# Transformer stack with two attention layers, two expert mixtures and an LSTM

A Trainium2 kernel in raw Bass, and a series of changes to it. Each change is traced through the code, then its result is given.

The kernel keeps all 2048 tokens in `X` as 16 tiles of 128 rows and normalises them four times with `ln_pass`. DVE computes the statistics and the normalised tile, PE transposes it, and ACT copies it into `xnT`. Layer 0 is cross attention followed by a dense mixture of eight experts. Layer 1 combines two attention outputs into the gates of an LSTM, followed by a feed-forward block and a routed expert stage that scatters tokens through `slots_in`. Each engine runs its own instruction stream, with Python and `Fori` loops over tiles and two-way buffers picked by the parity `p`. Counting semaphores such as `ln_xn`, `v_ready` and `xo_ready` are the only order between engines, and the PSUM tensors `SC`, `PJ`, `PT` and `MI` are shared by the stages.

## The inputs

The reference program's inputs, by name, type and shape:

~~~text
x: float32 [32, 64, 128]
ctx_1024: float32 [32, 64, 128]
mask_Bx1x1xS2_ff0: float32 [32, 1, 1, 64]
L0_xattn_w_q: float32 [128, 128]
L0_xattn_b_q: float32 [128]
L0_xattn_w_k: float32 [128, 128]
L0_xattn_b_k: float32 [128]
L0_xattn_w_v: float32 [128, 128]
L0_xattn_b_v: float32 [128]
L0_xattn_w_o: float32 [128, 128]
L0_xattn_b_o: float32 [128]
L0_ffn_shared_gate: float32 [128, 352]
L0_ffn_shared_up: float32 [128, 352]
L0_ffn_shared_down: float32 [352, 128]
L0_ffn_routed_gate: float32 [7, 128, 352]
L0_ffn_routed_up: float32 [7, 128, 352]
L0_ffn_routed_down: float32 [7, 352, 128]
L0_ffn_Wr: float32 [128, 7]
L0_ffn_routing_bias: float32 [7]
L1_xattn_tgt_bias: float32 [1, 1, 64, 64]
L1_xattn_src_wq: float32 [128, 128]
L1_xattn_src_bq: float32 [128]
L1_xattn_src_wk: float32 [128, 128]
L1_xattn_src_bk: float32 [128]
L1_xattn_src_wv: float32 [128, 128]
L1_xattn_src_bv: float32 [128]
L1_xattn_src_wo: float32 [128, 128]
L1_xattn_src_bo: float32 [128]
L1_xattn_tgt_wq: float32 [128, 128]
L1_xattn_tgt_bq: float32 [128]
L1_xattn_tgt_wk: float32 [128, 128]
L1_xattn_tgt_bk: float32 [128]
L1_xattn_tgt_wv: float32 [128, 128]
L1_xattn_tgt_bv: float32 [128]
L1_xattn_tgt_wo: float32 [128, 128]
L1_xattn_tgt_bo: float32 [128]
L1_xattn_lstm_w: float32 [384, 512]
L1_xattn_lstm_b: float32 [512]
L1_xattn_ffn_w1: float32 [128, 512]
L1_xattn_ffn_b1: float32 [512]
L1_xattn_ffn_w2: float32 [512, 128]
L1_xattn_ffn_b2: float32 [128]
L1_ffn_wg: float32 [128, 8]
L1_ffn_w1: float32 [8, 128, 512]
L1_ffn_b1: float32 [8, 512]
L1_ffn_w2: float32 [8, 512, 128]
L1_ffn_b2: float32 [8, 128]
~~~

## The kernel

This version passes the check below. Parts that the changes do not touch are left out, as marked.

~~~python
from contextlib import ExitStack
import concourse.bass as bass
import numpy as np
from concourse import mybir
F32 = mybir.dt.float32
U32 = mybir.dt.uint32
I32 = mybir.dt.int32
ALU = mybir.AluOpType
ACT = mybir.ActivationFunctionType
AX = mybir.AxisListType
P = 128
D = 128
B, S = 32, 64
T = B * S
NT = T // P
H, DK = 16, 8
RG = 4
HR = H // RG
NC = H // 2
E0, HID = 8, 352
NR = E0 - 1
CH = [(0, 128), (128, 128), (256, 96)]
E1, DFF = 8, 512
NF = DFF // P
CAP = int(1.25 * T / E1)
SL = [(0, 128), (128, 128), (256, 64)]
NSLOT = E1 * CAP
NOWHERE = 65536.0
QSCALE = float(DK) ** -0.5
EPS = 1e-5
GRP = 4
WARM = 4
BURST = 20
WARM_LSTM = 4
NU0, NU1 = NT, 2 * NT
C_BQ, C_BK, C_BV = [0, 3, 6], [1, 4, 7], [2, 5, 8]
C_BO1, C_BO2 = 9, 10
C_LB, C_F1, C_B1 = 11, 15, 19
N_COLS = C_B1 + E1 * NF
def wait(eng, sem, value):
    if isinstance(value, int) and value <= 0:
        return
    eng.wait_ge(sem, value)
def steps(eng, n, step):
    step(0, 0)
    step(1, 1)
    if n > 4:
        with eng.Fori(1, n // 2 - 1) as g:
            step(2 * g, 0)
            step(2 * g + 1, 1)
    step(n - 2, 0)
    step(n - 1, 1)
def build(nc, io, out):
    with ExitStack() as ctx:
        def sb(name, shape, dt=F32):
            return ctx.enter_context(nc.sbuf_tensor(name, shape, dt))
        def psum(name, shape):
            return ctx.enter_context(nc.psum_tensor(name, shape, F32))
        def sem(name):
            return ctx.enter_context(nc.semaphore(name))
        slots_in = nc.dram_tensor("slots_in", (NSLOT, D), F32, kind="Internal").ap()
        slots_out = nc.dram_tensor("slots_out", (NSLOT, D), F32, kind="Internal").ap()
        X = sb("X", [P, NT, D])
        xnT = sb("xnT", [P, T])
        Hall = sb("Hall", [P, B, S])
        G = sb("G", [P, S, 4 * B])
        big = G[:, :, :].rearrange("p t g -> p (t g)")
        hT = [big[:, i * 1536:(i + 1) * 1536].rearrange("p (c t) -> p c t", c=3) for i in range(2)]
        sg = [big[:, 3072 + i * 512:3584 + i * 512] for i in range(2)]
        F1T = [big[:, i * 2048:(i + 1) * 2048].rearrange("p (c t) -> p c t", c=4) for i in range(2)]
        XN = big[:, 4096:6144].rearrange("p (i d) -> p i d", i=NT)
        gath = big[:, 6144:8192].rearrange("p (i d) -> p i d", i=NT)
        zeros = big[:, 0:NSLOT * D // P]
        warm = sb("warm", [P, 512], mybir.dt.bfloat16)
        xn = [sb(f"xn{i}", [P, D]) for i in range(2)]
        xs = [sb(f"xs{i}", [P, P]) for i in range(2)]
        st = sb("st", [P, NT, 6])
        mean = sb("mean", [P, NT])
        var = sb("var", [P, NT])
        guess = sb("guess", [P, NT], I32)
        rstd = sb("rstd", [P, NT])
        nw = sb("nw", [P, NT])
        kvs = [sb(f"kvs{i}", [P, P]) for i in range(2)]
        qT = [sb(f"qT{i}", [P, P]) for i in range(2)]
        kexp = [sb(f"kexp{i}", [P, HR, P]) for i in range(2)]
# ... lines 86 to 106 left out
        b2r = sb("b2r", [P, E1, D])
        msk = sb("msk", [P, NT, S])
        tb = sb("tb", [P, S])
        ident = sb("ident", [P, P])
        tri = sb("tri", [P, P])
        ones = sb("ones", [P, P])
        hm = sb("hm", [P, HR])
        small = sb("small", [P, NR * NR + 2 * E1])
        before = small[:, 0:NR * NR]
        rev = small[:, NR * NR:NR * NR + E1]
        ebase = small[:, NR * NR + E1:]
        lg = sb("lg", [P, NT, 8])
        ra = sb("ra", [P, NT, NR, NR])
        rbf = sb("rbf", [P, NT, NR, NR])
        r1 = sb("r1", [P, NT, 8])
        r2 = sb("r2", [P, NT, 8])
        r3 = sb("r3", [P, NT, 8])
        r4 = sb("r4", [P, NT, 8])
        r5 = sb("r5", [P, NT, 8])
        v1, v2, v3, v4, v5 = (sb(f"v{i}", [P, NT]) for i in range(1, 6))
        slot = sb("slot", [P, NT], U32)
        th = [sb(f"th{i}", [P, 4, B]) for i in range(2)]
        tc = [sb(f"tc{i}", [P, B]) for i in range(2)]
        c2 = [sb(f"c2{i}", [P, B]) for i in range(2)]
        la = [sb(f"la{i}", [P, B]) for i in range(2)]
        lb = [sb(f"lb{i}", [P, B]) for i in range(2)]
        h2 = [sb(f"h2{i}", [P, B]) for i in range(2)]
        xin = [sb(f"xin{i}", [P, 3, D]) for i in range(2)]
        xsT = [sb(f"xsT{i}", [P, CAP]) for i in range(2)]
        w1s = [sb(f"w1s{i}", [P, DFF]) for i in range(2)]
        w2s = [sb(f"w2s{i}", [P, NF, D]) for i in range(2)]
        hE = [sb(f"hE{i}", [P, NF, CAP]) for i in range(2)]
        yo = [sb(f"yo{i}", [P, 3, D]) for i in range(2)]
        SC = psum("SC", [P, RG, 512])
        PJ = psum("PJ", [P, 512])
        PT = psum("PT", [P, 2, 512])
        MI = psum("MI", [P, 512])
        TPB = [MI, PJ]
        names = """x_loaded consts_loaded attn_w_loaded moe0_w_loaded late_w_loaded zero_ready zero_stored
            prep_done prep_step
            ln_stats ln_newton ln_xn ln_transposed ln_evacuated logits_done logits_copied
            xn_kept
            proj_done q_ready kexp_ready v_ready scores_done biased_done max_done soft_done exp_done
            pt_done pt_copied pv_done recip_done norm_done ot_done ot_copied wo_done xo_ready resid_done
            ct_ready g_done g_copied kv_copied bo_added b2_added
            route_one route_step sig_ready route_done
            gu_done silu_done h_done down_done acc_done
            gates_done tanh_done ab_done c_done tc_done h_ready h_kept
            f_done relu_done f2_done f_added
            gate_step gexp_ready onehot_ready count_done slots_ready scattered
            xin_transposed xin_copied e1_done e1_relu_a e1_relu_v e2_done y_ready
            gath_zero gathered combined out_stored""".split()
        s = {n: sem(n) for n in names}
        kv_loaded = [sem(f"kv_loaded{i}") for i in range(2)]
        xin_loaded = [sem(f"xin_loaded{i}") for i in range(2)]
        y_stored = [sem(f"y_stored{i}") for i in range(2)]
        N_CONST, N_ATTN, N_MOE, N_LATE = 9, 1, 5, 9
        block = ctx.enter_context(nc.Block())
        @block.sync
        def _(sp):
            sp.dma_start(X[:, :, :], io["x"].rearrange("(i p) d -> p i d", p=P)).then_inc(s["x_loaded"], 16)
            for dst, src in ((ident, "ident"), (cols, "cols"), (hm, "hm"), (small, "small"), (rows, "rows"),
                             (rb, "rb"), (tri, "tri"), (wr, "wr"), (wg1, "wg1")):
                sp.dma_start(dst[:].rearrange("p a b -> p (a b)") if len(dst.shape) == 3 else dst[:, :],
                             io[src]).then_inc(s["consts_loaded"], 16)
            sp.dma_start(wat[:, :, :], io["wat"]).then_inc(s["attn_w_loaded"], 16)
            def ctx_tile(i, p):
                sp.dma_start(kvs[p][:, :], io["ctxT"][:, bass.ds(i * P, P)]).then_inc(kv_loaded[p], 16)
            def load0(n, p):
                wait(sp, s["proj_done"], n - 1)
                ctx_tile(n, p)
            load0(0, 0)
            load0(1, 1)
            sp.dma_start(wg[:, :, :], io["wg"]).then_inc(s["moe0_w_loaded"], 16)
            sp.dma_start(wu[:, :, :], io["wu"]).then_inc(s["moe0_w_loaded"], 16)
            for c in range(2):
                sp.dma_start(wd[:, :, c, :], io["wd"][:, c * P:c * P + P, :].rearrange("e p d -> p e d")
                             ).then_inc(s["moe0_w_loaded"], 16)
            sp.dma_start(wd[0:96, :, 2, :], io["wd"][:, 256:352, :].rearrange("e p d -> p e d")
                         ).then_inc(s["moe0_w_loaded"], 16)
            with sp.Fori(1, NU0 // 2) as g:
                load0(2 * g, 0)
                load0(2 * g + 1, 1)
            for dst, src in ((lw[:, :, :], io["lw"]), (f1[:, :], io["f1"]),
# ... lines 191 to 193 left out
                             (tb[0:64, :], io["tb"]), (tb[64:128, :], io["tb"]), (ones[:, :], io["ones"])):
                sp.dma_start(dst, src).then_inc(s["late_w_loaded"], 16)
            sp.wait_ge(s["zero_ready"], 1)
            sp.dma_start(slots_in.rearrange("(p r) d -> p (r d)", p=P), zeros).then_inc(s["zero_stored"], 16)
# ... lines 198 to 200 left out
            def store_expert(e, p):
                sp.wait_ge(s["y_ready"], e + 1)
                sp.dma_start(slots_out[bass.ds(e * CAP, 256), :].rearrange("(c p) d -> p c d", p=P),
                             yo[p][:, 0:2, :]).then_inc(y_stored[p], 16)
                sp.dma_start(slots_out[bass.ds(e * CAP + 256, 64), :], yo[p][0:64, 2, :]
                             ).then_inc(y_stored[p], 16)
            def load_expert(e, p):
# ... lines 208 to 210 left out
                rows_e = slots_in[bass.ds(e * CAP, CAP), :]
                sp.dma_start(w1s[p][:, :], io["e1w1"][bass.ds(e * P, P), :]).then_inc(xin_loaded[p], 16)
                sp.dma_start(w2s[p][:, :, :], io["e1w2"][bass.ds(e * DFF, DFF), :].rearrange(
                    "(c p) d -> p c d", p=P)).then_inc(xin_loaded[p], 16)
# ... lines 215 to 226 left out
        def _(pool):
            k = [0]
            def link(ins):
                k[0] += 1
                ins.then_inc(s["prep_step"], 1)
                pool.wait_ge(s["prep_step"], k[0])
# ... lines 233 to 240 left out
            pool.memset(h2[1][:, :], 0.0).then_inc(s["h_ready"], 1)
            pool.sem_inc(s["h_kept"], 2)
            pool.wait_ge(s["consts_loaded"], 16 * N_CONST)
            def scaled(ap, factor):
                link(pool.tensor_scalar(ap, ap, factor, None, ALU.mult))
            for a in range(3):
                scaled(cols[:, C_BQ[a]:C_BQ[a] + 1], QSCALE)
            link(pool.tensor_tensor(cols[:, C_BO1:C_BO1 + 1], cols[:, C_BO1:C_BO1 + 1], cols[:, C_BO2:C_BO2 + 1],
                                    ALU.add))
            scaled(cols[:, C_LB:C_LB + 1], 0.5)
            scaled(cols[:, C_LB + 2:C_LB + 4], 0.5)
            pool.sem_inc(s["prep_done"], 1)
            pool.wait_ge(s["ln_xn"], NT)
            pool.tensor_tensor(X[:, :, :], X[:, :, :], rows[:, 0:1, :].broadcast_to([P, NT, D]), ALU.add
                               ).then_inc(s["bo_added"], 1)
            pool.wait_ge(s["bo_added"], 1)
            def resid(n, p):
                pool.wait_ge(s["xo_ready"], n + 1)
                xt = X[:, bass.ds(n, 1), :].rearrange("p a d -> p (a d)")
                pool.tensor_tensor(xt, xo[p][:, :], xt, ALU.add).then_inc(s["resid_done"], 1)
            pool.sem_inc(s["resid_done"], 2)
            steps(pool, NU0, resid)
            pool.wait_ge(s["late_w_loaded"], 16 * N_LATE)
            scaled(lw[:, :, 0:P], 0.5)
            scaled(lw[:, :, 2 * P:4 * P], 0.5)
            scaled(lw[:, 2, :], 0.5)
            scaled(f1[:, :], 0.5)
            pool.sem_inc(s["prep_done"], 1)
            pool.wait_ge(s["ln_evacuated"], 3 * NT)
            with pool.Fori(0, NT) as i:
                wait(pool, s["proj_done"], NU0 + 2 * i)
                pool.tensor_copy(kvs[1][:, :], xnT[:, bass.ds(i * P, P)]).then_inc(s["kv_copied"], 1)
            pool.tensor_tensor(X[:, :, :], X[:, :, :], rows[:, 1:2, :].broadcast_to([P, NT, D]), ALU.add
                               ).then_inc(s["b2_added"], 1)
            with pool.Fori(0, S // 2) as g:
                for u in range(2):
                    t = 2 * g + u
                    pool.wait_ge(s["h_ready"], t + 2)
                    pool.tensor_copy(Hall[:, :, bass.ds(t, 1)], h2[u][:, :].unsqueeze(2)).then_inc(s["h_kept"], 1)
            pool.wait_ge(s["f_added"], GRP)
            pool.memset(gath, 0.0).then_inc(s["gath_zero"], 1)
            def keep(i, p):
                wait(pool, s["ln_xn"], 3 * NT + i + 1)
                pool.tensor_copy(XN[:, bass.ds(i, 1), :], xn[p][:, :].unsqueeze(1)).then_inc(s["xn_kept"], 1)
            steps(pool, NT, keep)
            pool.wait_ge(s["slots_ready"], 1)
            pool.wait_ge(s["zero_stored"], 16)
            pool.wait_ge(s["xn_kept"], NT)
            for i in range(NT):
                pool.indirect_dma_start(slots_in, bass.IndirectOffsetOnAxis(ap=slot[:, i:i + 1], axis=0),
# ... lines 291 to 301 left out
        def _(pe):
            pe.wait_ge(s["consts_loaded"], 16 * N_CONST)
            def ln_pass(r, w_logits):
                def step(i, p):
                    m = r * NT + i
                    wait(pe, s["ln_xn"], m + 1)
                    wait(pe, s["ln_evacuated"], m - 1)
                    pe.transpose(TPB[p][:, 0:P], xn[p][:, :], ident[:, :]).then_inc(s["ln_transposed"], 1)
                    if w_logits is not None:
                        k = (r // 2) * NT + i
                        wait(pe, s["ln_evacuated"], m + 1)
                        wait(pe, s["logits_copied"], k - 1)
                        pe.matmul(SC[:, p, 0:8], xs[p][:, :], w_logits, start=True, stop=True
                                  ).then_inc(s["logits_done"], 1)
                steps(pe, NT, step)
            def proj(a, n, i, p):
                if a == 0 or a == 1:
                    cnt = (NU0 // 2 + i + 1) if a == 1 else None
                    if a == 1:
                        pe.wait_ge(kv_loaded[0], 16 * cnt)
                    elif isinstance(n, int):
                        pe.wait_ge(kv_loaded[p], 16 * (n // 2 + 1))
                    else:
                        pe.wait_ge(kv_loaded[p], 8 * (n - p) + 16)
                else:
                    pe.wait_ge(s["kv_copied"], i + 1)
                wait(pe, s["v_ready"], n)
                if a == 2:
                    wait(pe, s["g_copied"], i - 1)
                keep_warm(PJ[:, :], WARM)
                xt = xnT[:, bass.ds(i * P, P)]
                pe.matmul(PJ[:, 0:P], wat[:, 4 * a, :], xt, start=True, stop=True)
                pe.matmul(PJ[:, P:2 * P], wat[:, 4 * a + 1, :], kvs[p][:, :], start=True, stop=True)
                for b in range(2):
                    for h in range(2):
                        last = pe.matmul(PJ[64 * h:64 * h + 64, (2 + b) * P:(3 + b) * P],
                                         kvs[p][:, S * b:S * b + S], wat[:, 4 * a + 2, :], start=True, stop=True)
                last.then_inc(s["proj_done"], 1)
            def keep_warm(bank, n):
                for _ in range(n):
                    pe.matmul(bank, warm[:, 0:P], warm[:, :], start=True, stop=True)
            def scores(n, p):
                pe.wait_ge(s["q_ready"], n + 1)
                pe.wait_ge(s["kexp_ready"], n + 1)
                wait(pe, s["soft_done"], n)
                for r in range(RG):
                    for b in range(2):
                        last = pe.matmul(SC[S * b:S * b + S, r, 0:HR * S], qT[p][32 * r:32 * r + 32, S * b:S * b + S],
                                         kexp[p][32 * r:32 * r + 32, :, S * b:S * b + S], start=True, stop=True)
                last.then_inc(s["scores_done"], 1)
            def probs_t(n, p):
                pe.wait_ge(s["exp_done"], n + 1)
                wait(pe, s["pt_copied"], n)
                for c in range(NC):
                    last = pe.transpose(PT[:, c // 4, (c % 4) * P:(c % 4) * P + P],
                                        sc[p][:, 2 * c:2 * c + 2, :], ident[:, :])
                last.then_inc(s["pt_done"], 1)
            def pv(n, p, last_wo):
                pe.wait_ge(s["pt_copied"], n + 1)
                pe.wait_ge(s["v_ready"], n + 1)
                last_wo()
                for c in range(NC):
                    for b in range(2):
                        last = pe.matmul(MI[S * b:S * b + S, 18 * c:18 * c + 18], PTs[p][:, c, S * b:S * b + S],
                                         vblk[p][:, c, b, :, :], start=True, stop=True)
                last.then_inc(s["pv_done"], 1)
            def out_t(n, p):
                pe.wait_ge(s["norm_done"], n + 1)
                pe.transpose(MI[:, 0:P], on[p][:, :, :], ident[:, :]).then_inc(s["ot_done"], 1)
            ln_pass(0, None)
            pe.wait_ge(s["attn_w_loaded"], 16 * N_ATTN)
            pe.wait_ge(s["prep_done"], 1)
            pe.wait_ge(s["ln_evacuated"], NT)
            def known(v, *values):
                return isinstance(v, int) and v in values
            def out0(n, p):
                pe.wait_ge(s["ot_copied"], n + 1)
                pe.matmul(MI[:, 0:P], oT[p][:, :], wat[:, 3, :], start=True, stop=True).then_inc(s["wo_done"], 1)
            def step0(n, p):
                scores(n, p)
                if not known(n, 0, 1):
                    out_t(n - 2, p)
                if not known(n, NU0 - 1):
                    proj(0, n + 1, n + 1, 1 - p)
                if not known(n, 0, 1):
                    out0(n - 2, p)
                if not known(n, 0):
                    pv(n - 1, 1 - p, lambda: wait(pe, s["xo_ready"], n - 1))
                probs_t(n, p)
            proj(0, 0, 0, 0)
            steps(pe, NU0, step0)
            out_t(NU0 - 2, 0)
            out0(NU0 - 2, 0)
            pv(NU0 - 1, 1, lambda: pe.wait_ge(s["xo_ready"], NU0 - 1))
            out_t(NU0 - 1, 1)
            out0(NU0 - 1, 1)
            ln_pass(1, wr[:, :])
            pe.wait_ge(s["ln_evacuated"], 2 * NT)
            pe.wait_ge(s["moe0_w_loaded"], 16 * N_MOE)
            pe.wait_ge(s["logits_copied"], NT)
            with pe.Fori(0, GRP) as q:
                xq = xnT[:, bass.ds(q * 512, 512)]
                def down(e):
                    k = q * E0 + e
                    pe.wait_ge(s["h_done"], 3 * k + 3)
                    pe.wait_ge(s["acc_done"], k + 1)
                    for t in range(4):
                        for c, (_, w) in enumerate(CH):
                            last = pe.matmul(PT[:, e % 2, t * P:t * P + P], hT[e % 2][0:w, c, t * P:t * P + P],
                                             wd[0:w, e, c, :], start=(c == 0), stop=(c == 2))
                    last.then_inc(s["down_done"], 1)
                for e in range(E0):
                    for c, (o, w) in enumerate(CH):
                        a = 3 * e + c
                        pe.wait_ge(s["h_done"], q * 3 * E0 + a - 1) if a >= 2 else (
                            pe.wait_ge(s["acc_done"], q * E0 + 2))
                        pe.matmul(SC[0:w, a % 2, :], wg[:, e, o:o + w], xq, start=True, stop=True)
                        pe.matmul(SC[0:w, 2 + a % 2, :], wu[:, e, o:o + w], xq, start=True, stop=True
                                  ).then_inc(s["gu_done"], 1)
                    if e:
                        down(e - 1)
                down(E0 - 1)
            ln_pass(2, None)
            pe.wait_ge(s["prep_done"], 2)
            def out1(i):
                pe.wait_ge(s["ot_copied"], NU0 + 2 * i + 2)
                pe.matmul(MI[:, 0:P], wat[:, 7, :], oT[0][:, :], start=True, stop=False)
                pe.matmul(MI[:, 0:P], wat[:, 11, :], oT[1][:, :], start=False, stop=True
                          ).then_inc(s["wo_done"], 1)
            def gates(i, n_proj):
                pe.wait_ge(s["ct_ready"], i + 1)
                pe.wait_ge(s["v_ready"], n_proj)
                xt = xnT[:, bass.ds(i * P, P)]
                for g in range(4):
                    pe.matmul(PJ[:, g * P:g * P + P], lw[:, 0, g * P:g * P + P], xt, start=True, stop=False)
                    last = pe.matmul(PJ[:, g * P:g * P + P], lw[:, 1, g * P:g * P + P], cT[:, :],
                                     start=False, stop=True)
                last.then_inc(s["g_done"], 1)
            def step1(i):
                n = NU0 + 2 * i
# ... lines 442 to 447 left out
                if not known(i, 0):
                    pv(n - 1, 1, lambda: pe.wait_ge(s["ot_copied"], n - 1))
                probs_t(n, 0)
                scores(n + 1, 1)
# ... lines 452 to 455 left out
                if not known(i, 0):
                    out1(i - 1)
                pv(n, 0, lambda: wait(pe, s["ct_ready"], i))
                probs_t(n + 1, 1)
            pe.wait_ge(s["ln_evacuated"], 3 * NT)
            keep_warm(PJ[:, :], BURST)
            proj(1, NU0, 0, 0)
# ... lines 463 to 468 left out
            gates(NT - 2, NU0 + NU1)
            pv(NU0 + NU1 - 1, 1, lambda: pe.wait_ge(s["ot_copied"], NU0 + NU1 - 1))
            out_t(NU0 + NU1 - 1, 1)
            out1(NT - 1)
# ... lines 473 to 488 left out
            for q in range(GRP):
# ... lines 490 to 496 left out
                for t in range(4):
                    for c in range(4):
                        last = pe.matmul(PT[:, q % 2, t * P:t * P + P], F1T[q % 2][:, c, t * P:t * P + P],
                                         f2[:, c, :], start=(c == 0), stop=(c == 3))
                last.then_inc(s["f2_done"], 1)
            ln_pass(3, wg1[:, :])
            pe.wait_ge(s["onehot_ready"], 1)
            pe.wait_ge(s["ln_evacuated"], 4 * NT)
            hot = r3[:, :, :].rearrange("p i e -> p (i e)")
            pe.matmul(PJ[:, 0:P], tri[:, :], hot, start=True, stop=True)
            pe.matmul(MI[:, 0:P], ones[:, :], hot, start=True, stop=True).then_inc(s["count_done"], 1)
            def expert_in(e, p):
                pe.wait_ge(xin_loaded[p], 64 * (e // 2 + 1) if isinstance(e, int) else 32 * (e - p) + 64)
                wait(pe, s["xin_copied"], e - 1)
                for c, (o, w) in enumerate(SL):
                    last = pe.transpose(PT[:, p, o:o + w], xin[p][0:w, c, :], ident[0:w, 0:w])
                last.then_inc(s["xin_transposed"], 1)
            def expert_mid(e, p):
                pe.wait_ge(s["xin_copied"], e + 1)
                for c in range(NF):
                    if c % 2 == 0:
                        wait(pe, s["e1_relu_a"], 2 * e - 1 + c // 2)
                    else:
                        wait(pe, s["e1_relu_v"], 2 * e - 1 + c // 2)
                    pe.matmul(SC[:, c, 0:CAP], w1s[p][:, c * P:c * P + P], xsT[p][:, :], start=True, stop=True
                              ).then_inc(s["e1_done"], 1)
            def expert_out(e, p):
                pe.wait_ge(s["e1_relu_a"], 2 * e + 2)
                pe.wait_ge(s["e1_relu_v"], 2 * e + 2)
                wait(pe, s["y_ready"], e - 1)
                for t, (o, w) in enumerate(SL):
                    for c in range(NF):
                        last = pe.matmul(TPB[p][0:w, t * P:t * P + P], hE[p][:, c, o:o + w], w2s[p][:, c, :],
                                         start=(c == 0), stop=(c == NF - 1))
                last.then_inc(s["e2_done"], 1)
            def expert(e, p):
                expert_mid(e, p)
                if not (isinstance(e, int) and e == E1 - 1):
                    expert_in(e + 1, 1 - p)
                expert_out(e, p)
            pe.wait_ge(s["slots_ready"], 1)
            expert_in(0, 0)
            steps(pe, E1, expert)
        @block.scalar
        def _(act):
            act.wait_ge(s["prep_done"], 1)
            def ln_pass(r):
                def step(i, p):
                    m = r * NT + i
                    wait(act, s["ln_transposed"], m + 1)
                    if r in (1, 3):
                        wait(act, s["logits_done"], (r // 2) * NT + i - 1)
                        act.activation(xs[p][:, :], TPB[p][:, 0:P], ACT.Copy)
                    act.activation(xnT[:, bass.ds(i * P, P)], TPB[p][:, 0:P], ACT.Copy
                                   ).then_inc(s["ln_evacuated"], 1)
                steps(act, NT, step)
            def q_copy(a, n, p):
                act.wait_ge(s["proj_done"], n + 1)
                act.activation(qT[p][:, :], PJ[:, 0:P], ACT.Identity, bias=cols[:, C_BQ[a]:C_BQ[a] + 1],
                               scale=QSCALE).then_inc(s["q_ready"], 1)
            def exp(n, p):
                act.wait_ge(s["soft_done"], n + 1)
                act.activation(sc[p][:, :, :], sc[p][:, :, :], ACT.Exp).then_inc(s["exp_done"], 1)
            def pt_copy(n, p):
                act.wait_ge(s["pt_done"], n + 1)
                for h in range(2):
                    last = act.activation(PTs[p][:, 4 * h:4 * h + 4, :], PT[:, h, :].rearrange("p (c t) -> p c t", c=4),
                                          ACT.Copy)
                last.then_inc(s["pt_copied"], 1)
            def ot_copy(a, n, p):
                act.wait_ge(s["ot_done"], n + 1)
                act.activation(oT[p][:, :], MI[:, 0:P], ACT.Identity, bias=cols[:, C_BV[a]:C_BV[a] + 1]
                               ).then_inc(s["ot_copied"], 1)
            ln_pass(0)
            def known(v, *values):
                return isinstance(v, int) and v in values
            def xo_copy(n, p):
                act.wait_ge(s["wo_done"], n + 1)
                act.wait_ge(s["resid_done"], n + 1)
                act.activation(xo[p][:, :], MI[:, 0:P], ACT.Copy).then_inc(s["xo_ready"], 1)
            def step0(n, p):
                if not known(n, 0, 1):
                    ot_copy(0, n - 2, p)
                if not known(n, NU0 - 1):
                    q_copy(0, n + 1, 1 - p)
                if not known(n, 0, 1):
                    xo_copy(n - 2, p)
                exp(n, p)
                pt_copy(n, p)
# ... lines 586 to 592 left out
            act.wait_ge(s["route_step"], 1)
            act.activation(r1[:, :, 0:NR], r1[:, :, 0:NR], ACT.Exp, scale=-1.0).then_inc(s["sig_ready"], 1)
            with act.Fori(0, GRP) as q:
                for e in range(E0):
                    for c, (_, w) in enumerate(CH):
                        a = 3 * e + c
                        act.wait_ge(s["gu_done"], q * 3 * E0 + a + 1)
                        act.activation(sg[a % 2][0:w, :], SC[0:w, a % 2, :], ACT.Silu).then_inc(s["silu_done"], 1)
            ln_pass(2)
            def ct_copy(i):
                act.wait_ge(s["wo_done"], NU0 + i + 1)
                wait(act, s["g_done"], i)
                act.activation(cT[:, :], MI[:, 0:P], ACT.Identity, bias=cols[:, C_BO1:C_BO1 + 1]
                               ).then_inc(s["ct_ready"], 1)
            def g_copy(i):
                act.wait_ge(s["g_done"], i + 1)
                src = PJ[:, :].rearrange("p (g b t) -> p g b t", g=4, b=2)
                dst = G[:, :, :].rearrange("p t (g b) -> p g b t", g=4)[:, :, bass.ds(2 * i, 2), :]
                for g in range(4):
                    last = act.activation(dst[:, g, :, :], src[:, g, :, :], ACT.Identity,
                                          bias=cols[:, C_LB + g:C_LB + g + 1])
                last.then_inc(s["g_copied"], 1)
# ... lines 615 to 660 left out
            def xin_copy(e, p):
                act.wait_ge(s["xin_transposed"], e + 1)
                act.activation(xsT[p][:, :], PT[:, p, 0:CAP], ACT.Copy).then_inc(s["xin_copied"], 1)
            def expert(e, p):
                wait(act, s["e2_done"], e - 1)
                for c in (0, 2):
                    act.wait_ge(s["e1_done"], NF * e + c + 1)
                    act.activation(hE[p][:, c, :], SC[:, c, 0:CAP], ACT.Relu,
                                   bias=cols[:, bass.ds(C_B1 + NF * e + c, 1)]).then_inc(s["e1_relu_a"], 1)
                if not (isinstance(e, int) and e == E1 - 1):
                    xin_copy(e + 1, 1 - p)
# ... lines 672 to 674 left out
        def _(dve):
# ... lines 676 to 678 left out
                def link(ins):
                    newton[0] += 1
                    ins.then_inc(s["ln_newton"], 1)
                    dve.wait_ge(s["ln_newton"], newton[0])
# ... lines 683 to 695 left out
            def ln_pass(r, copy_logits):
                def stats(i, p):
                    dve.bn_stats(st[:, bass.ds(i, 1), :].rearrange("p a d -> p (a d)"),
                                 X[:, bass.ds(i, 1), :].rearrange("p a d -> p (a d)")).then_inc(s["ln_stats"], 1)
                steps(dve, NT, stats)
                dve.wait_ge(s["ln_stats"], (r + 1) * NT)
                rsqrt()
                def step(i, p):
                    m = r * NT + i
                    xt = X[:, bass.ds(i, 1), :].rearrange("p a d -> p (a d)")
                    wait(dve, s["ln_transposed"], m - 1)
                    if r == 3:
                        wait(dve, s["xn_kept"], i - 1)
                    dve.tensor_scalar(xn[p][:, :], xt, mean[:, bass.ds(i, 1)],
                                      rstd[:, bass.ds(i, 1)], ALU.subtract, ALU.mult
                                      ).then_inc(s["ln_xn"], 1)
                    if copy_logits and not (isinstance(i, int) and i == 0):
                        logits(i - 1, 1 - p)
                def logits(i, p):
                    dve.wait_ge(s["logits_done"], (r // 2) * NT + i + 1)
                    dve.tensor_copy(lg[:, bass.ds(i, 1), :].rearrange("p a e -> p (a e)"), SC[:, p, 0:8]
                                    ).then_inc(s["logits_copied"], 1)
                steps(dve, NT, step)
                if copy_logits:
                    logits(NT - 1, 1)
            def front(a, n, p):
                dve.wait_ge(s["q_ready"], n + 1)
                wait(dve, s["scores_done"], n - 1)
                k_in = PJ[:, P:2 * P].unsqueeze(1).broadcast_to([P, HR, P])
                alone = hm[:, :].unsqueeze(2).broadcast_to([P, HR, P])
                dve.scalar_tensor_tensor(kexp[p][:, :, :], k_in, cols[:, C_BK[a]:C_BK[a] + 1], alone, ALU.add, ALU.mult
                ).then_inc(s["kexp_ready"], 1)
                wait(dve, s["pv_done"], n - 1)
                for h in range(2):
                    src = PJ[64 * h:64 * h + 64, 2 * P:4 * P].rearrange("p (b c h d) -> p c b h d", b=2, c=NC, h=2)
                    last = dve.tensor_copy(vblk[p][64 * h:64 * h + 64, :, :, h, 0:DK], src[:, :, :, h, :])
                last.then_inc(s["v_ready"], 1)
            def soft(a, n, p, bias):
                dve.wait_ge(s["scores_done"], n + 1)
# ... lines 735 to 738 left out
                if a == 0:
# ... lines 740 to 742 left out
                    dve.tensor_tensor(t4, ps, mx[p][:, :].rearrange("p (r j) -> p r j", r=RG).unsqueeze(3).broadcast_to(
                        [P, RG, HR, S]), ALU.subtract).then_inc(s["soft_done"], 1)
                else:
                    dve.tensor_tensor(t4, ps, bias.broadcast_to([P, H, S]).rearrange("p (r j) k -> p r j k", r=RG), ALU.add
                                      ).then_inc(s["biased_done"], 1)
                    dve.wait_ge(s["biased_done"], n - NU0 + 1)
                    dve.tensor_reduce(mx[p][:, :], t, AX.X, ALU.max).then_inc(s["max_done"], 1)
                    dve.wait_ge(s["max_done"], n + 1)
                    dve.tensor_tensor(t, t, mx[p][:, :].unsqueeze(2).broadcast_to([P, H, S]), ALU.subtract
                                      ).then_inc(s["soft_done"], 1)
            def norm(n, p):
                dve.wait_ge(s["pv_done"], n + 1)
                o = MI[:, 0:18 * NC].rearrange("p (h d) -> p h d", h=H)
                dve.reciprocal(rs[p][:, :].unsqueeze(2), o[:, :, DK:DK + 1]).then_inc(s["recip_done"], 1)
                dve.wait_ge(s["recip_done"], n + 1)
                wait(dve, s["ot_done"], n - 1)
                dve.tensor_tensor(on[p][:, :, :], o[:, :, 0:DK], rs[p][:, :].unsqueeze(2).broadcast_to([P, H, DK]),
                                  ALU.mult).then_inc(s["norm_done"], 1)
            ln_pass(0, False)
            dve.wait_ge(s["prep_done"], 1)
            front(0, 0, 0)
            def step0(n, p):
                soft(0, n, p, None)
                if not (isinstance(n, int) and n == NU0 - 1):
                    front(0, n + 1, 1 - p)
                if not (isinstance(n, int) and n == 0):
                    norm(n - 1, 1 - p)
            steps(dve, NU0, step0)
            norm(NU0 - 1, 1)
            dve.wait_ge(s["resid_done"], NU0 + 2)
            ln_pass(1, True)
            dve.wait_ge(s["logits_copied"], NT)
            dve.tensor_tensor(r1[:, :, 0:NR], lg[:, :, 0:NR], rb[:, :].unsqueeze(1).broadcast_to([P, NT, NR]),
                              ALU.mult).then_inc(s["route_one"], 1)
            dve.wait_ge(s["route_one"], 1)
            dve.tensor_scalar(r1[:, :, 0:NR], r1[:, :, 0:NR], -88.0, None, ALU.max).then_inc(s["route_step"], 1)
            dve.wait_ge(s["sig_ready"], 1)
            dve.tensor_scalar(r5[:, :, 0:NR], r1[:, :, 0:NR], 1.0, None, ALU.add).then_inc(s["route_one"], 1)
            dve.wait_ge(s["route_one"], 2)
            dve.reciprocal(r2[:, :, 0:NR], r5[:, :, 0:NR]).then_inc(s["route_one"], 1)
            dve.wait_ge(s["route_one"], 3)
            pr = r2[:, :, 0:NR]
            p_j = pr.unsqueeze(2).broadcast_to([P, NT, NR, NR])
            p_e = pr.unsqueeze(3).broadcast_to([P, NT, NR, NR])
            dve.tensor_tensor(ra[:, :, :, :], p_j, p_e, ALU.is_gt)
            dve.tensor_tensor(rbf[:, :, :, :], p_j, p_e, ALU.is_equal).then_inc(s["route_step"], 1)
            dve.wait_ge(s["route_step"], 2)
            flat = rbf[:, :, :, :].rearrange("p i e j -> p i (e j)")
            dve.tensor_tensor(flat, flat, before.unsqueeze(1).broadcast_to([P, NT, NR * NR]), ALU.mult
                              ).then_inc(s["route_step"], 1)
            dve.wait_ge(s["route_step"], 3)
            dve.tensor_tensor(ra[:, :, :, :], ra[:, :, :, :], rbf[:, :, :, :], ALU.add).then_inc(s["route_step"], 1)
            dve.wait_ge(s["route_step"], 4)
            dve.tensor_reduce(r5[:, :, 0:NR], ra[:, :, :, :], AX.X, ALU.add).then_inc(s["route_step"], 1)
            dve.wait_ge(s["route_step"], 5)
            dve.scalar_tensor_tensor(r3[:, :, 0:NR], r5[:, :, 0:NR], 1.5, pr, ALU.is_lt, ALU.mult
                                     ).then_inc(s["route_step"], 1)
            dve.wait_ge(s["route_step"], 6)
            dve.tensor_reduce(v1[:, :], r3[:, :, 0:NR], AX.X, ALU.add).then_inc(s["route_step"], 1)
            dve.wait_ge(s["route_step"], 7)
            dve.reciprocal(v2[:, :], v1[:, :]).then_inc(s["route_step"], 1)
# ... lines 804 to 809 left out
            with dve.Fori(0, GRP) as q:
                def acc(e):
# ... lines 812 to 818 left out
                    for t in range(4):
                        xt = X[:, bass.ds(4 * q + t, 1), :].rearrange("p a d -> p (a d)")
                        w = r4[:, bass.ds(4 * q + t, 1), e - 1:e].rearrange("p a e -> p (a e)")
                        last = dve.scalar_tensor_tensor(xt, PT[:, e % 2, t * P:t * P + P], w, xt, ALU.mult, ALU.add)
                    last.then_inc(s["acc_done"], 1)
                for e in range(E0):
                    for c, (_, w) in enumerate(CH):
# ... lines 826 to 835 left out
            def step1(i, _):
                n = NU0 + 2 * i
                first, final = (isinstance(i, int) and i == k for k in (0, NT - 1))
                soft(1, n, 0, msk[:, bass.ds(i, 1), :])
                front(2, n + 1, 1)
                if not first:
                    norm(n - 1, 1)
                soft(2, n + 1, 1, tb[:, :].unsqueeze(1))
                if not final:
                    front(1, n + 2, 0)
                norm(n, 0)
# ... lines 847 to 874 left out
            def link(ins):
                k[0] += 1
                ins.then_inc(s["gate_step"], 1)
                dve.wait_ge(s["gate_step"], k[0])
            def wide(v):
                return v[:, :].unsqueeze(2).broadcast_to([P, NT, E1])
# ... lines 881 to 931 left out
def kernel(**inputs):
# ... lines 933 to 977 left out
    for name, arr in io.items():
        arr = _np.ascontiguousarray(arr)
        arrays[f"in_{name}"] = arr
        aps[name] = nc.dram_tensor(f"in_{name}", arr.shape, _mybir.dt.from_np(arr.dtype), kind="ExternalInput").ap()
    out = nc.dram_tensor("out_dram", (T, D), F32, kind="ExternalOutput").ap()
# ... lines 983 to 986 left out
~~~

## The check

Each version is built for the chip and then run in the instruction-level simulator with its race detector on. The run must end, and the outputs must be finite and agree with the reference within bounds. A version can fail by a data race (a PSUM bank conflict among them), a semaphore race, a deadlock, NaN or inf, wrong values, a read of memory that it has not written, or a refusal by the build. The simulator fills memory that was never written with NaN and refuses most reads of bytes that still belong to an earlier tile.

## Change 1, to the kernel above

~~~diff
--- before.py
+++ after.py
@@ -250,10 +250,11 @@
             scaled(cols[:, C_LB:C_LB + 1], 0.5)
             scaled(cols[:, C_LB + 2:C_LB + 4], 0.5)
             pool.sem_inc(s["prep_done"], 1)
-            pool.wait_ge(s["ln_xn"], NT)
+            pool.wait_ge(s["ln_xn"], GRP)
             pool.tensor_tensor(X[:, :, :], X[:, :, :], rows[:, 0:1, :].broadcast_to([P, NT, D]), ALU.add
                                ).then_inc(s["bo_added"], 1)
             pool.wait_ge(s["bo_added"], 1)
+            pool.wait_ge(s["moe0_w_loaded"], 16 * N_MOE)
             def resid(n, p):
                 pool.wait_ge(s["xo_ready"], n + 1)
                 xt = X[:, bass.ds(n, 1), :].rearrange("p a d -> p (a d)")
~~~

The change lowers pool's wait on `ln_xn` before the in-place bias add to `X` from `NT` to `GRP`, and adds a wait on `moe0_w_loaded` ahead of `resid`. Two things are to be checked: whether every read of `X` by DVE in `ln_pass(0)` is complete before pool's add writes it, and whether `moe0_w_loaded` reaches `16 * N_MOE` without needing any later pool instruction.

In `ln_pass(0)` DVE runs `bn_stats` over `X`, then one `tensor_scalar` per tile that reads `X[:, bass.ds(i, 1), :]` and adds 1 to `ln_xn`. Tile i brings the count to i + 1, so 16 would mean that all NT = 16 tiles have been read. Pool's new wait passes at GRP = 4, when tiles 0 to 3 have been read. The add behind it writes `X[:, :, :]`, which is all 16 tiles. DVE's `step` waits on `ln_transposed` m - 1, a count raised by PE, and not on `bo_added`. DVE's reads of tiles 4 to 15 therefore have no order against pool's write.

For `moe0_w_loaded`, SP issues `wg`, `wu`, two slices of `wd` and the 96-row tail, 5 × 16 = 80. Before them stand `load0(0, 0)` and `load0(1, 1)`, whose wait values -1 and 0 return at once. That wait is met without pool.

The first place breaks with a data race on `X`: tile 4 may be read with the bias already added, while its `mean` and `rstd` belong to the old values.

Verdict: it fails with a data race.

Result: the version failed with a data race.

~~~text
RaceCondition: Single-core race (core 0)
READ(X) without proper synchronization with prior op WRITE(X) which is Pool instruction #22, but this READ is only synchronized with Pool instructions through #21.
Prior Instruction I-292 :  PL TensorTensor wait:S[ln_xn]>=4 out=[dt.float32@X_set:[[2048, 128], [1, 2048]]] in=[dt.float32@X_set:[[2048, 128], [1, 2048]], dt.float32@rows_set:[[256, 128], [0, 16], [1, 128]]] op=AluOpType.add  update:S[bo_added]++1
[cut]
~~~

## Change 2, to the kernel above

~~~diff
--- before.py
+++ after.py
@@ -326,8 +326,6 @@
                 else:
                     pe.wait_ge(s["kv_copied"], i + 1)
                 wait(pe, s["v_ready"], n)
-                if a == 2:
-                    wait(pe, s["g_copied"], i - 1)
                 keep_warm(PJ[:, :], WARM)
                 xt = xnT[:, bass.ds(i * P, P)]
                 pe.matmul(PJ[:, 0:P], wat[:, 4 * a, :], xt, start=True, stop=True)
@@ -340,10 +338,13 @@
             def keep_warm(bank, n):
                 for _ in range(n):
                     pe.matmul(bank, warm[:, 0:P], warm[:, :], start=True, stop=True)
-            def scores(n, p):
+            def scores(n, p, layer1=False):
                 pe.wait_ge(s["q_ready"], n + 1)
                 pe.wait_ge(s["kexp_ready"], n + 1)
-                wait(pe, s["soft_done"], n)
+                if layer1:
+                    wait(pe, s["biased_done"], n - NU0)
+                else:
+                    wait(pe, s["soft_done"], n)
                 for r in range(RG):
                     for b in range(2):
                         last = pe.matmul(SC[S * b:S * b + S, r, 0:HR * S], qT[p][32 * r:32 * r + 32, S * b:S * b + S],
~~~

The change removes the wait on `g_copied` from `proj` for `a == 2` and gives `scores` a `layer1` option that waits on `biased_done` instead of `soft_done`. Two things are to be checked: whether the remaining waits order `proj`'s writes to `PJ` after `g_copy`'s reads of it, and whether `scores`, as `step1` calls it, writes `SC` only after DVE has read the previous scores.

`gates` fills all of `PJ` and raises `g_done`. ACT's `g_copy(i)` waits `g_done` i + 1, reads `PJ` in four activations and raises `g_copied`. `out1(i - 2)` stands near the end of `step1(i - 1)`, so `gates(i - 2)`, which needs its `ct_ready`, falls in the next step. The deleted wait, `g_copied` i - 1, made `proj` for tile i follow `g_copy(i - 2)`. What is left is `kv_copied` i + 1 and `v_ready` n. Pool's copy of tile i waits for `proj_done` NU0 + 2 * i. `v_ready` counts `front` on earlier projections, and `gates` waits on it too before overwriting `PJ`. Neither speaks of `g_copy`, so PE runs from `gates` into `keep_warm(PJ[:, :], WARM)` and the projections while ACT reads `PJ`.

`step1` calls `scores(n + 1, 1)` without `layer1`, so it still waits `soft_done` n + 1, the closing subtraction of `soft(n)`. `SC` stays ordered.

The fault is on `PJ`: the Trainium skill's page "PSUM — Partial Sum Buffer" says a TensorE write and a ScalarE read of one bank and quadrant collide without arbitration.

Verdict: it fails with a data race.

Result: the version failed with a data race.

~~~text
PsumBankConflict: PSUM bank conflict (core 0): Activation READ(PJ) and the earlier PE WRITE(PJ) both use PSUM bank 4, partitions 0-31, and nothing orders them: the earlier instruction is PE instruction #1553 and engine Activation is only synchronized with PE instructions through #1547. Two engines may not access one 2048-byte PSUM bank within the same 32-partition quadrant at the same time, reads included and whether or not their bytes overlap (here partitions 0-127 on PE and 0-127 on Activation): the bank is one single-ported RAM per partition and the hardware does not arbitrate. On trn2 the NEFF runs to completion and NRT reports TRAINIUM_NC_ERROR_TYPE_PSUM_COLLISION (NRT_EXEC_COMPLETED_WITH_ERR, code 1004), a colliding read can return corrupted data and a colliding Activation or DVE write is mostly dropped; measured for every pairing of a PE write, an Activation read or write and a DVE read or write in one block, clean across quadrants and across banks. Order the two with a semaphore wait, or put them on different banks. (neuron-cc's scheduler fences such pairs, in a pass concourse does not run; Tile serializes the accesses to each PSUM bank.)
[cut]
~~~

## Change 3, to the kernel above

~~~diff
--- before.py
+++ after.py
@@ -758,6 +758,12 @@
                 wait(dve, s["ot_done"], n - 1)
                 dve.tensor_tensor(on[p][:, :, :], o[:, :, 0:DK], rs[p][:, :].unsqueeze(2).broadcast_to([P, H, DK]),
                                   ALU.mult).then_inc(s["norm_done"], 1)
+            def resid0(n):
+                if isinstance(n, int) and n == 0:
+                    dve.wait_ge(s["bo_added"], 1)
+                dve.wait_ge(s["wo_done"], n + 1)
+                xt = X[:, bass.ds(n, 1), :].rearrange("p a d -> p (a d)")
+                dve.tensor_tensor(xt, MI[:, 0:P], xt, ALU.add).then_inc(s["resid_done"], 1)
             ln_pass(0, False)
             dve.wait_ge(s["prep_done"], 1)
             front(0, 0, 0)
@@ -767,9 +773,11 @@
                     front(0, n + 1, 1 - p)
                 if not (isinstance(n, int) and n == 0):
                     norm(n - 1, 1 - p)
+                    resid0(n - 1)
             steps(dve, NU0, step0)
             norm(NU0 - 1, 1)
-            dve.wait_ge(s["resid_done"], NU0 + 2)
+            resid0(NU0 - 1)
+            dve.wait_ge(s["resid_done"], NU0)
             ln_pass(1, True)
             dve.wait_ge(s["logits_copied"], NT)
             dve.tensor_tensor(r1[:, :, 0:NR], lg[:, :, 0:NR], rb[:, :].unsqueeze(1).broadcast_to([P, NT, NR]),
~~~

The change adds `resid0`, with which DVE adds the output projection from `MI` into `X` during layer 0, and sets DVE's final `resid_done` wait to `NU0`. Two things are to be checked: whether each tile's attention output enters `X` exactly once across `resid0` and pool's `resid`, and whether `resid0` finishes reading `MI` before `pv` writes it again.

For tile n, `out0` leaves the projection in `MI[:, 0:P]`. ACT's `xo_copy` moves it to `xo[p]`, and `steps(pool, NU0, resid)` still adds that to `X`. `resid0` adds `MI[:, 0:P]` to the same tile, so the output enters twice. `pv` rewrites `MI` after `xo_ready`, which ACT raises. `resid0` raises nothing that `pv` waits on, so its read is unprotected.

A third place is met before both. `resid_done` now has two sources: pool with `pool.sem_inc(s["resid_done"], 2)` and one per `resid`, and DVE with one per `resid0`. `xo_copy(0)` waits `resid_done` 1. Pool's 2 follow `bo_added`; DVE's first follows `bo_added` and `wo_done` 1. Nothing orders these two, so either can meet the wait: a semaphore race. It stands before ACT's own read of `MI`, and pool's first add needs the `xo_ready` behind it.

The harm is real. `xo_copy(2)` waits 3, meant as 2 plus pool's `resid(0)`, yet 2 plus DVE's `resid0(0)` is also 3, and `xo[0]` may be overwritten unread.

Verdict: it fails with a semaphore race.

Result: the version failed with a semaphore race.

~~~text
SemaphoreRace: Activation (I-2378) waits for semaphore $135 resid_done >= 1, which can be met by Pool (I-294) (incremented it to 2) and also by DVE (I-3148) (incremented it to 3): on hardware the wait may pass after either.
~~~
